# A change to a kernel

A Trainium2 kernel in raw Bass. Each change is traced through the code before it is run; then its result is given, and at the end why.

## The inputs

From the reference program:

~~~python
kernel_name = 'mk_xattn_seq_d2_seqx_r4_9b0c7c'
~~~

The reference program's inputs, by name, type and shape:

~~~text
x: float32 [16, 256, 256]
ctx_1024: float32 [16, 77, 256]
mask_BxS_ff1: float32 [16, 256]
L0_xattn_sa_wq: float32 [256, 256]
L0_xattn_sa_wk: float32 [256, 256]
L0_xattn_sa_wv: float32 [256, 256]
L0_xattn_sa_wo: float32 [256, 256]
L0_xattn_ca_wq: float32 [256, 256]
L0_xattn_ca_wk: float32 [256, 256]
L0_xattn_ca_wv: float32 [256, 256]
L0_xattn_ca_wo: float32 [256, 256]
L0_xattn_ff_w1: float32 [1024, 256]
L0_xattn_ff_b1: float32 [1024]
L0_xattn_ff_w2: float32 [256, 1024]
L0_xattn_ff_b2: float32 [256]
L0_xattn_ln1_g: float32 [256]
L0_xattn_ln1_b: float32 [256]
L0_xattn_ln2_g: float32 [256]
L0_xattn_ln2_b: float32 [256]
L0_xattn_ln3_g: float32 [256]
L0_xattn_ln3_b: float32 [256]
L1_xattn_Wq: float32 [256, 256]
L1_xattn_bq: float32 [256]
L1_xattn_Wk: float32 [256, 256]
L1_xattn_bk: float32 [256]
L1_xattn_Wv: float32 [256, 256]
L1_xattn_bv: float32 [256]
L1_xattn_Wg: float32 [512, 256]
L1_xattn_bg: float32 [256]
~~~

## The kernel

This version passes the check below. Parts that the changes do not touch are left out, as marked.

~~~python
from contextlib import ExitStack
import concourse.bass as bass
from concourse import mybir
F32 = mybir.dt.float32
F32R = mybir.dt.float32r
BF16 = mybir.dt.bfloat16
I32 = mybir.dt.int32
ACT = mybir.ActivationFunctionType
ALU = mybir.AluOpType
AX = mybir.AxisListType
P = 128
B = 16
S = 256
# ... lines 14 to 19 left out
QT = S // P
# ... lines 21 to 23 left out
G = 4
SCALE = 1.0 / 16.0
MASK = -1e10
# ... lines 27 to 53 left out
def mm3(pe, out, a, b, kts, start=True, stop=True):
    last = None
    seq = [(kt, x, y) for kt in kts for x, y in ((0, 0), (1, 0), (0, 1))]
    for n, (kt, x, y) in enumerate(seq):
        last = pe.matmul(out, a(x, kt), b(y, kt), start=start and n == 0, stop=stop and n == len(seq) - 1)
    return last
def setup_constants(nc, sem, t):
    zeroed, made = sem("const_zeroed"), sem("const_made")
    with nc.Block() as block:
        @block.gpsimd
        def _(pool):
            nc.gpsimd.memset(t.ident[:], 0.0).then_inc(zeroed, 1)
            nc.gpsimd.memset(t.identb[:], 0.0).then_inc(zeroed, 1)
            nc.gpsimd.memset(t.maskb[:], 0.0).then_inc(zeroed, 1)
            pool.wait_ge(zeroed, 3)
            for m in (t.ident, t.identb):
                nc.gpsimd.affine_select(out=m[:], in_=m[:], compare_op=ALU.not_equal, fill=1.0, base=0,
                                        pattern=[[-1, P]], channel_multiplier=1).then_inc(made, 1)
            nc.gpsimd.affine_select(out=t.maskb[:], in_=t.maskb[:], compare_op=ALU.is_ge, fill=MASK, base=0,
                                    pattern=[[0, G], [-1, P]], channel_multiplier=1).then_inc(made, 1)
def context_products(nc, ctx, sem, t, a, sw, d):
    sb = lambda n, s, ty: ctx.enter_context(nc.sbuf_tensor("x_" + n, s, ty))
    ps = lambda n: ctx.enter_context(nc.psum_tensor("x_" + n, [P, 512], F32))
# ... lines 77 to 83 left out
    raw = {n: spare(KT * CT + KT * D * i, D) if i < 11 else sb("raw_" + n, [P, KT, D], F32)[:] for i, n in enumerate(names)}
# ... lines 85 to 98 left out
    rowf, row = sb("rowf", [1, 2 * D], F32), sb("row", [1, 2, 2 * D], F32R)
# ... lines 100 to 118 left out
    with nc.Block() as block:
        @block.sync
        def _(sp):
            src = a["ctxT"].rearrange("(k p) c -> p k c", p=P)
            for i, (c0, cn) in enumerate(CCH):
# ... lines 124 to 155 left out
        def _(pe):
            mt = nc.tensor.matmul
            def plain(out, a_, b_, start=True, stop=True):
                for kt in range(KT):
                    last = mt(out, a_(kt), b_(kt), start=start and kt == 0, stop=stop and kt == KT - 1, skip_group_check=True)
# ... lines 161 to 200 left out
            for c, (c0, cn) in enumerate(CCH):
# ... lines 202 to 217 left out
        def _(act):
# ... lines 219 to 227 left out
            for c, (c0, cn) in enumerate(CCH):
# ... lines 229 to 252 left out
            for c, (c0, cn) in enumerate(CCH):
# ... lines 254 to 271 left out
        def _(dve):
# ... lines 273 to 277 left out
            for c, (c0, cn) in enumerate(CCH):
# ... lines 279 to 294 left out
            nc.vector.tensor_tensor(rowf[:, D:2 * D], vec[0:1, D:2 * D], bgr[:], ALU.add).then_inc(s_rowb, 1)
# ... lines 296 to 299 left out
            for n in range(KT * NC):
# ... lines 301 to 303 left out
                nc.vector.scalar_tensor_tensor(fold[:, c0 // SC:(c0 + cn) // SC, 1, ot, 0:SC], byb(kps[n % 2], 0, cn), colv[:, ot:ot + 1],
                                               f32(fold[:, c0 // SC:(c0 + cn) // SC, 0, ot, 0:SC]), ALU.add, ALU.subtract).then_inc(s_al, 1)
            for c, (c0, cn) in enumerate(CCH):
                dve.wait_ge(s_cb, c + 1)
                nc.vector.tensor_scalar(cbf[:, c0:c0 + cn], kps[c % 2][0:1, 0:cn], cb0[:], SCALE, ALU.add, ALU.mult).then_inc(s_cbf, 1)
            for c, (c0, cn) in enumerate(CCH):
# ... lines 310 to 338 left out
def cross_feed_forward(nc, ctx, sem, t, b1, b2, ln1, ln2, q_dram, d, w1_dram, w2_dram):
    sb = lambda n, s, d: ctx.enter_context(nc.sbuf_tensor("c_" + n, s, d))
    ps = lambda n: ctx.enter_context(nc.psum_tensor("c_" + n, [P, 512], F32))
# ... lines 342 to 353 left out
    nm = [sb(f"nm{i}", [P, P], F32) for i in range(2)]
# ... lines 355 to 373 left out
    s_ps, st_ps, av_ps, hy, qm, down = ps("s"), ps("st"), ps("av"), ps("hy"), ps("qm"), ps("down")
# ... lines 375 to 380 left out
    names = ("z", "zr", "h", "ht", "xh", "xl", "q", "p1", "r1", "p2", "p3", "score", "max", "mt", "mh", "ml", "scoreT", "exp",
             "av", "tr", "rc", "on", "nt", "oh", "ol", "y", "res", "stat", "agg", "dev", "z2", "z2r", "h2", "ht2",
             "kept", "fxh", "fxl", "up", "hh", "hid", "hl", "down", "fres", "fstat", "fagg", "rest_dev", "fdev")
    (s_z, s_zr, s_h, s_ht, s_xh, s_xl, s_q, s_p1, s_r1, s_p2, s_p3, s_s, s_max, s_mt, s_mh, s_ml, s_st, s_exp, s_av, s_tr,
# ... lines 385 to 389 left out
    with nc.Block() as block:
# ... lines 391 to 428 left out
        def _(pe):
            mt = nc.tensor.matmul
# ... lines 431 to 462 left out
            def scores(c, u):
                if not real(c) or u >= US:
                    return
                qt, heads = u // 3, groups[u % 3]
# ... lines 467 to 469 left out
                atleast(pe, s_max, n)
                for i, h in enumerate(heads):
                    last = mt(s_ps[:, i * SC:(i + 1) * SC], sq[c % NSTK][0:KS, h, qt * P:(qt + 1) * P],
                              sk[c % NSTK][0:KS, h, :], start=True, stop=True, skip_group_check=True)
                last.then_inc(s_s, 1)
            def turn_max(c):
# ... lines 476 to 479 left out
                pe.wait_ge(s_max, US * (c + 1))
                pe.wait_ge(s_r1, min(c + 3, B))
                nc.tensor.transpose(qm[:, 0:P], nm[c % 2][:], t.ident[:]).then_inc(s_mt, 1)
            def scores_turned(g):
# ... lines 484 to 491 left out
                for i in range(2):
                    h = 2 * u + i
                    last = mt(st_ps[0:SC, i * S:(i + 1) * S], sk[c % NSTK][:, h, :], sq[c % NSTK][:, h, :],
                              start=True, stop=True, skip_group_check=True)
                last.then_inc(s_st, 1)
            def values(rr):
# ... lines 498 to 504 left out
                for i in range(4):
                    last = mt(av_ps[32 * i:32 * i + 32, ro * S:ro * S + S], vc[c % NSTK][:, 4 * r + i, :],
                              pT[(2 * rr + i // 2) % NPT][:, i % 2 * S:i % 2 * S + S], start=True, stop=True, skip_group_check=True)
# ... lines 508 to 529 left out
            def down_tile(c, m):
# ... lines 531 to 537 left out
                for qt in range(QT):
                    for i, (x, y) in enumerate(((0, 0), (1, 0), (0, 1))):
                        last = mt(down[:, qt * D:(qt + 1) * D], (hh, hl)[x][:, m, qt * P:(qt + 1) * P], w2[y][:, m, :],
                                  start=m == 0 and qt == 0 and i == 0, stop=m == FT - 1 and i == 2, skip_group_check=True)
# ... lines 542 to 651 left out
        def _(dve):
# ... lines 653 to 695 left out
            def maxes(c, u):
                if not real(c) or u >= US:
                    return
                qt, heads = u // 3, groups[u % 3]
# ... lines 700 to 702 left out
                nc.vector.tensor_reduce(nm[c % 2][:, QT * heads[0] + qt:QT * heads[-1] + qt + 1:QT],
                                        s_ps[:, 0:len(heads) * SC].rearrange("p (h k) -> p h k", k=SC),
                                        AX.X, ALU.max, negate=True).then_inc(s_max, 1)
# ... lines 706 to 741 left out
            def residual(c):
# ... lines 743 to 746 left out
                nc.vector.tensor_tensor(r, hy[:].rearrange("p (q d) -> p q d", q=QT), r, ALU.add).then_inc(s_res, 1)
# ... lines 748 to 756 left out
            def hidden(n):
# ... lines 758 to 762 left out
                nc.vector.tensor_scalar(hid[n % NHID][:], up[n % 2][:, 0:S], b1[:, m:m + 1], 0.0, ALU.add, ALU.max).then_inc(s_hid, 1)
            def feed_residual(c):
# ... lines 765 to 769 left out
                nc.vector.tensor_tensor(r, down[:].rearrange("p (q d) -> p q d", q=QT), r, ALU.add).then_inc(s_fres, 1)
# ... lines 771 to 780 left out
            for v in nm:
# ... lines 782 to 826 left out
        def _(pool):
            def shifted_rows(c):
# ... lines 829 to 831 left out
                nc.gpsimd.tensor_tensor(t.res[:, QT * c:QT * c + QT, :], z1[:], ln1[1].unsqueeze(1).broadcast_to([P, QT, D]),
                                        ALU.add).then_inc(s_h, 1)
            def shifted_rows2(c):
# ... lines 835 to 837 left out
                nc.gpsimd.tensor_tensor(t.res[:, QT * c:QT * c + QT, :], z2[:], ln2[1].unsqueeze(1).broadcast_to([P, QT, D]),
                                        ALU.add).then_inc(s_h2, 1)
            def keep(c):
# ... lines 841 to 844 left out
                nc.gpsimd.tensor_tensor(r, r, b2[:].unsqueeze(1).broadcast_to([P, QT, D]), ALU.add).then_inc(s_kept, 1)
# ... lines 846 to 858 left out
                                        ALU.mult).then_inc(s_on, 1)
            def o_low(c):
                if not real(c):
                    return
                pool.wait_ge(s_oh, c + 1)
                atleast(pool, s_y, c)
                nc.gpsimd.tensor_tensor(ol[:], o[:], f32(oh[:]), ALU.subtract).then_inc(s_ol, 1)
            def hidden_low(n):
                c, m = divmod(n, FT)
                if not real(c):
                    return
                pool.wait_ge(s_hid, n + 1)
                nc.gpsimd.tensor_tensor(hl[:, m, :], hid[n % NHID][:], f32(hh[:, m, :]), ALU.subtract).then_inc(s_hl, 1)
            for n, s in slots:
                g = U * n + s
                hidden_low(g - UP_LAG - 2)
                if s == 0:
                    o_low(n - 3)
                if s == 1:
                    scale(n - 2, 0)
                if s == 2:
                    shifted_rows(n + 3)
                if s == 3:
                    shifted_rows2(n - 4)
                if s == 4:
                    part_three(n + 2)
                if s == 5:
                    scale(n - 2, 1)
                if s == 6:
                    keep(n - 5)
def deviation_guess(nc, step, base, mv, v, y, q):
    nc.vector.tensor_scalar(v, mv, D / (D - 1.0), TINY, ALU.mult, ALU.max).then_inc(step, 1)
    nc.vector.wait_ge(step, base + 1)
    nc.vector.tensor_scalar(y.bitcast(I32), v.bitcast(I32), -0.5, ROOT_BITS, ALU.mult, ALU.add).then_inc(step, 1)
    nc.vector.wait_ge(step, base + 2)
    nc.vector.scalar_tensor_tensor(q, y, ROOT_SLOPE, y, ALU.mult, ALU.mult).then_inc(step, 1)
def deviation_refine(nc, step, base, v, y, q, w):
    nc.vector.wait_ge(step, base + 3)
    nc.vector.tensor_tensor(q, q, v, ALU.mult).then_inc(step, 1)
    nc.vector.wait_ge(step, base + 4)
    nc.vector.scalar_tensor_tensor(y, q, ROOT_SHIFT, y, ALU.add, ALU.mult).then_inc(step, 1)
    nc.vector.wait_ge(step, base + 5)
    nc.vector.scalar_tensor_tensor(q, y, -0.5, y, ALU.mult, ALU.mult).then_inc(step, 1)
    nc.vector.tensor_tensor(w, v, y, ALU.mult).then_inc(step, 1)
def deviation_invert(nc, step, base, v, q, w, out):
    nc.vector.wait_ge(step, base + 7)
    nc.vector.tensor_tensor(q, q, v, ALU.mult).then_inc(step, 1)
    nc.vector.wait_ge(step, base + 8)
    nc.vector.scalar_tensor_tensor(w, q, 1.5, w, ALU.add, ALU.mult).then_inc(step, 1)
    nc.vector.wait_ge(step, base + 9)
    nc.vector.tensor_scalar(w, w, 1.0, EPS, ALU.mult, ALU.add).then_inc(step, 1)
    nc.vector.wait_ge(step, base + 10)
    nc.vector.reciprocal(out, w).then_inc(step, 1)
def reciprocal_deviation(nc, step, base, mv, v, y, q, w, out):
    deviation_guess(nc, step, base, mv, v, y, q)
    deviation_refine(nc, step, base, v, y, q, w)
    deviation_invert(nc, step, base, v, q, w, out)
def self_attention(nc, ctx, sem, t, wq, wk, wv, wo, x_dram, xT_dram, qk_dram):
    sb = lambda n, s, d: ctx.enter_context(nc.sbuf_tensor("a_" + n, s, d))
    ps = lambda n, c: ctx.enter_context(nc.psum_tensor("a_" + n, [P, c], F32))
    KX = KS + 2
    PAIR_OF_ONES = 1.0 + 0x3F80 / 2.0 ** 23
    U = 12
    NU = U * B
    NSTK, NPT, NVP = 4, 6, 4
    ST_LAG, EXP_LAG, SEL_LAG, AV_LAG = 20, 21, 22, 25
    x = t.x
    xh = [sb(f"xh{i}", [P, KT, S], F32R) for i in range(2)]
    xl = [sb(f"xl{i}", [P, KT, S], F32R) for i in range(2)]
    parts = [sb(f"parts{i}", [P, 2, 3, KT, S], BF16) for i in range(2)]
    rest = sb("rest", [P, 2 * KT, S], F32)
    sq = [sb(f"sq{i}", [KX, H, S], BF16) for i in range(NSTK)]
    sk = [sb(f"sk{i}", [KX, H, S], BF16) for i in range(NSTK)]
    vpad = [sb(f"vpad{i}", [P, QT, H, 2 * DH], F32) for i in range(NVP)]
    nm = [sb(f"nm{i}", [P, P], F32) for i in range(2)]
    mT = [sb(f"mT{i}", [64, P], BF16) for i in range(2)]
    pT = [sb(f"pT{i}", [P, 512], F32) for i in range(NPT)]
    tr = [sb(f"tr{i}", [P, 512], F32) for i in range(2)]
    rc = [sb(f"rc{i}", [P, 16], F32) for i in range(2)]
    on = [sb(f"on{i}", [P, 8, 2, DH], F32) for i in range(2)]
# ... lines 939 to 944 stand in the diff
    misc = ps("misc", 1024)
    bank0, bank1 = misc[:, 0:512], misc[:, 512:1024]
    x_loaded = [sem("x_loaded") for _ in range(2)]
    res_loaded = [sem("res_loaded") for _ in range(2)]
    stored = [sem("parts_stored") for _ in range(2)]
    stacked = [sem("stacked") for _ in range(NSTK)]
    shifted = [sem("shift_rows") for _ in range(2)]
    raw_loaded = sem("a_next_weights")
    nm_made, sk_ones, v_ones = sem("a_max_zeroed"), sem("a_stack_ones"), sem("a_value_ones")
    names = ("xh", "xl", "qk", "p1", "r1", "p2", "p3", "v", "vev", "score", "max", "mt", "mh", "ml", "scoreT", "exp", "sel",
             "av", "tr", "rc", "on", "nt", "oh", "ol", "y", "res", "stat", "agg", "wh", "wl", "root")
    (s_xh, s_xl, s_qk, s_p1, s_r1, s_p2, s_p3, s_v, s_vev, s_s, s_max, s_mt, s_mh, s_ml, s_st, s_exp, s_sel, s_av, s_tr, s_rc,
     s_on, s_nt, s_oh, s_ol, s_y, s_res, s_stat, s_agg, s_wh, s_wl, s_root) = (sem("a_" + n) for n in names)
    slots = [(n, s) for n in range(-3, B + 5) for s in range(U)]
    real = lambda b: 0 <= b < B
    def score_unit(u):
        if u < 4:
            return 0, range(4 * u, 4 * u + 4), P
        return 1, range(2 * (u - 4), 2 * (u - 4) + 2), S
    def turned_unit(u):
        r, i = divmod(u, 3)
        if i < 2:
            return 0, range(4 * r + 2 * i, 4 * r + 2 * i + 2), 0
        return 1, range(4 * r, 4 * r + 4), P
    with nc.Block() as block:
        @block.sync
        def _(sp):
            def load_x(c):
                atleast(sp, s_xl, c - 1)
                sp.dma_start(x[c % 2][:], xT_dram[c].rearrange("(k p) s -> p k s", p=P)).then_inc(x_loaded[c % 2], 16)
            def store_parts(c):
                sp.wait_ge(s_p3, c + 1)
                sp.dma_start(qk_dram[c].rearrange("w t (p x) -> p (w t) x", p=P),
                             parts[c % 2][:].rearrange("p w t k s -> p (w t) (k s)")).then_inc(stored[c % 2], 16)
            def load_stacks(c):
                sp.wait_ge(stored[c % 2], 16 * (c // 2 + 1))
                atleast(sp, s_st, U * (c - NSTK + 1))
                q, k, done = sq[c % NSTK], sk[c % NSTK], stacked[c % NSTK]
                src = qk_dram[c].rearrange("w t (d x) -> w t d x", d=DH)
                row = 0
                for term, n in ((0, 3), (1, 2), (2, 1)):
                    sp.dma_start(q[row:row + n * DH].rearrange("r h s -> r (h s)"),
                                 src[0, term].unsqueeze(1).broadcast_to([DH, n, H * S])).then_inc(done, 16)
                    sp.dma_start(k[row:row + n * DH].rearrange("r h s -> r (h s)"),
                                 src[1, 0:n].rearrange("t d x -> d t x")).then_inc(done, 16)
                    row += n * DH
            for n in range(-2, B):
                if real(n + 4):
                    load_x(n + 4)
                if real(n + 2):
                    store_parts(n + 2)
                    load_stacks(n + 2)
                    if n == 4:
                        for w, src in t.next_weights:
                            sp.dma_start(w[:], src).then_inc(raw_loaded, 16)
                    sp.dma_start(t.res[:, QT * (n + 2):QT * (n + 2) + QT, :], x_dram[n + 2]).then_inc(res_loaded[n % 2], 16)
        @block.tensor
        def _(pe):
            mt = nc.tensor.matmul
            def scores(g):
                c, u = divmod(g, U)
                if not real(c):
                    return
                qt, heads, w = score_unit(u)
                if u == 0:
# ... lines 1010 to 1020 stand in the diff
                    return
                pe.wait_ge(s_max, U * (c + 1))
                pe.wait_ge(s_vev, min(c + 3, B))
                nc.tensor.transpose(bank0[:, 0:P], nm[c % 2][:], t.ident[:]).then_inc(s_mt, 1)
            def scores_turned(g):
                c, u = divmod(g, U)
                if not real(c):
                    return
                kt, heads, q0 = turned_unit(u)
                w = S - q0
                if g == 0:
                    pe.wait_ge(sk_ones, NSTK)
                if u == 0:
                    pe.wait_ge(shifted[c % 2], 16 * (c // 2 + 1))
                atleast(pe, s_exp, g - 1)
                for i, h in enumerate(heads):
                    last = mt(st_ps[g % 2][:, i * w:(i + 1) * w], sk[c % NSTK][:, h, kt * P:(kt + 1) * P],
                              sq[c % NSTK][:, h, q0:S], start=True, stop=True, skip_group_check=True)
                last.then_inc(s_st, 1)
            def values(rr):
                c, r = divmod(rr, 4)
                if not real(c):
                    return
                j, ro = divmod(r, 2)
                if rr == 0:
                    pe.wait_ge(v_ones, NVP)
                pe.wait_ge(s_sel, 3 * rr + 3)
                if r == 0:
                    pe.wait_ge(s_vev, c + 1)
                if ro == 0:
                    atleast(pe, s_tr, 2 * (c - 1) + j + 1)
                col = ro * S
                for i in range(4):
                    mt(av_ps[j][32 * i:32 * i + 32, col:col + S], vpad[c % NVP][:, 0, 4 * r + i, :],
                       pT[(3 * rr + i // 2) % NPT][:, i % 2 * S:i % 2 * S + S], start=True, stop=False, skip_group_check=True)
                for i in range(4):
                    last = mt(av_ps[j][32 * i:32 * i + 32, col + P:col + S], vpad[c % NVP][:, 1, 4 * r + i, :],
                              pT[(3 * rr + 2) % NPT][:, i * P:(i + 1) * P], start=False, stop=True, skip_group_check=True)
                last.then_inc(s_av, 1)
            def project_qk(c, i):
                if not real(c):
                    return
                if i == 0:
                    pe.wait_ge(s_xl, c + 1)
                    atleast(pe, s_vev, c)
                    atleast(pe, s_ml, c - 2)
                    atleast(pe, s_res, c - 5)
                w, ot = divmod(i, 2)
                last = mm3(nc.tensor, misc[:, i * S:(i + 1) * S], lambda a, kt: (wq, wk)[w][a][:, kt, ot * P:(ot + 1) * P],
                           lambda a, kt: (xh, xl)[a][c % 2][:, kt, :], range(KT))
                if i == 3:
                    last.then_inc(s_qk, 1)
            def project_v(c, kt_):
                if not real(c):
                    return
                if kt_ == 0:
                    pe.wait_ge(s_r1, c + 1)
                last = mm3(nc.tensor, bank0[:, kt_ * D:(kt_ + 1) * D], lambda a, kt: (xh, xl)[a][c % 2][:, kt, kt_ * P:(kt_ + 1) * P],
                           lambda a, kt: wv[a][:, kt, :], range(KT))
                if kt_ == 1:
                    last.then_inc(s_v, 1)
            def project_out(c, qt):
                if not real(c):
                    return
                if qt == 0:
                    pe.wait_ge(s_ol, c + 1)
                    pe.wait_ge(s_r1, min(c + 6, B))
                    atleast(pe, s_res, c)
                last = mm3(nc.tensor, bank1[:, qt * D:(qt + 1) * D], lambda a, kt: (oh, ol)[a][:, kt, qt * P:(qt + 1) * P],
                           lambda a, kt: wo[a][:, kt, :], range(KT))
                if qt == 1:
                    last.then_inc(s_y, 1)
            for n, s in slots:
                g = U * n + s
                scores(g)
                if s >= 10:
                    project_out(n - 3, s - 10)
                if s == 1:
                    turn_max(n - 1)
                if 3 <= s < 7:
                    project_qk(n + 2, s - 3)
                if s in (9, 10):
                    project_v(n + 2, s - 9)
                scores_turned(g - ST_LAG)
                if (g - AV_LAG) % 3 == 0:
                    values((g - AV_LAG) // 3)
        @block.scalar
        def _(act):
            def x_high(c):
                if not real(c):
                    return
                atleast(act, x_loaded[c % 2], 16 * (c // 2))
                atleast(act, s_v, c - 1)
                nc.scalar.activation(xh[c % 2][:], x[c % 2][:], ACT.Copy).then_inc(s_xh, 1)
            def part_one(c):
                if not real(c):
                    return
                act.wait_ge(s_qk, c + 1)
                atleast(act, stored[c % 2], 16 * (c // 2))
                nc.scalar.activation(parts[c % 2][:, :, 0, :, :], misc[:].rearrange("p (w k s) -> p w k s", w=2, k=KT),
                                     ACT.Copy).then_inc(s_p1, 1)
            def spread_v(c):
                if not real(c):
                    return
                act.wait_ge(s_v, c + 1)
                atleast(act, s_av, 4 * (c - NVP + 1))
                nc.scalar.activation(vpad[c % NVP][:, :, :, 0:DH], bank0.rearrange("p (k h d) -> p k h d", k=QT, d=DH),
                                     ACT.Copy).then_inc(s_vev, 1)
            def shift_high(c):
                if not real(c):
                    return
                act.wait_ge(s_mt, c + 1)
                atleast(act, shifted[c % 2], 16 * (c // 2))
                nc.scalar.activation(mT[c % 2][0:2 * H], bank0[0:2 * H, 0:P], ACT.Copy).then_inc(s_mh, 1)
            def shift_rows(c):
                if not real(c):
                    return
                act.wait_ge(s_ml, c + 1)
                act.dma_start(sq[c % NSTK][KS:KX].rearrange("r h s -> r (h s)"), mT[c % 2][:]).then_inc(shifted[c % 2], 16)
            def exps(g):
                if not real(g // U):
                    return
                act.wait_ge(s_st, g + 1)
                atleast(act, s_av, (g - NPT) // 3 + 1)
                nc.scalar.activation(pT[g % NPT][:], st_ps[g % 2][:], ACT.Exp).then_inc(s_exp, 1)
            def o_high(c):
                if not real(c):
                    return
                act.wait_ge(s_nt, 2 * (c + 1))
                atleast(act, s_y, c)
                nc.scalar.activation(oh[:], o[c % 2][:], ACT.Copy).then_inc(s_oh, 1)
            def next_weight_high(i):
                act.wait_ge(raw_loaded, 16 * 2)
                nc.scalar.activation(t.next_split[i][0][:], t.next_weights[i][0][:], ACT.Copy, scale=t.next_scale[i]).then_inc(s_wh, 1)
            x_high(0)
            x_high(1)
            for n, s in slots:
                if s == 2:
                    shift_high(n - 1)
                exps(U * n + s - EXP_LAG)
                if s == 1:
                    o_high(n - 3)
                if s == 3:
                    shift_rows(n - 1)
                if s == 7:
                    part_one(n + 2)
                if n == 10 and s in (4, 10):
                    next_weight_high(s // 10)
                if s == 9 and n >= -1:
                    x_high(n + 3)
                if s == 11:
                    spread_v(n + 2)
        @block.vector
        def _(dve):
            def maxes(g):
                c, u = divmod(g, U)
                if not real(c):
                    return
                qt, heads, w = score_unit(u)
# ... lines 1180 to 1188 stand in the diff
                dve.wait_ge(s_mh, c + 1)
                nc.vector.tensor_tensor(mT[c % 2][2 * H:4 * H], bank0[0:2 * H, 0:P], mT[c % 2][0:2 * H], ALU.subtract).then_inc(s_ml, 1)
            def remainder(c):
                if not real(c):
                    return
                dve.wait_ge(s_p1, c + 1)
                atleast(dve, s_p3, c)
                nc.vector.tensor_tensor(rest[:].rearrange("p (w k) s -> p w k s", w=2),
                                        misc[:].rearrange("p (w k s) -> p w k s", w=2, k=KT),
                                        parts[c % 2][:, :, 0, :, :], ALU.subtract).then_inc(s_r1, 1)
            def turn_av(c, j):
                if not real(c):
                    return
                dve.wait_ge(s_av, 4 * c + 2 * j + 2)
                atleast(dve, s_on, 2 * (c - 1) + j + 1)
                nc.vector.transpose(tr[j][:], av_ps[j][:]).then_inc(s_tr, 1)
                dve.wait_ge(s_tr, 2 * c + j + 1)
                nc.vector.reciprocal(rc[j][:], tr[j][:].rearrange("p (a r) -> p a r", r=32)[:, :, DH]).then_inc(s_rc, 1)
            def turn_back(c, j):
                if not real(c):
                    return
                dve.wait_ge(s_on, 2 * c + j + 1)
                atleast(dve, s_oh, c - 1)
                atleast(dve, s_ol, c - 1)
                nc.vector.transpose(o[c % 2][:, j, :], on[j][:].rearrange("p q o d -> p (q o d)")).then_inc(s_nt, 1)
            def residual(c):
                if not real(c):
                    return
                dve.wait_ge(s_y, c + 1)
                dve.wait_ge(res_loaded[c % 2], 16 * (c // 2 + 1))
                r = t.res[:, QT * c:QT * c + QT, :]
                nc.vector.tensor_tensor(r, bank1.rearrange("p (q d) -> p q d", q=QT), r, ALU.add).then_inc(s_res, 1)
            def moments(c, qt):
                if not real(c):
                    return
                n = QT * c + qt
                dve.wait_ge(s_res, c + 1)
                atleast(dve, s_agg, n)
                nc.vector.bn_stats(stat[:], t.res[:, n, :]).then_inc(s_stat, 1)
                dve.wait_ge(s_stat, n + 1)
                nc.vector.bn_aggr(t.mv[:, n, :], stat[:]).then_inc(s_agg, 1)
            def next_weight_low(i):
                dve.wait_ge(s_wh, i + 1)
                nc.vector.scalar_tensor_tensor(t.next_split[i][1][:], t.next_weights[i][0][:], t.next_scale[i], f32(t.next_split[i][0][:]),
                                               ALU.mult, ALU.subtract).then_inc(s_wl, 1)
            for v in nm:
                nc.vector.memset(v[:], 0.0).then_inc(nm_made, 1)
            dve.wait_ge(nm_made, 2)
            for n, s in slots:
                if s == 0:
                    residual(n - 4)
                maxes(U * n + s)
                if s == 2:
                    shift_low(n - 1)
                if s == 1:
                    turn_back(n - 3, 1)
                if s == 3:
                    moments(n - 4, 0)
                if s == 4:
                    moments(n - 4, 1)
                if n == 10 and s in (6, 11):
                    next_weight_low(s // 11)
                if n == B and s == 9:
                    n12 = QT * (B - 4)
                    dve.wait_ge(s_agg, n12)
                    reciprocal_deviation(nc, s_root, 0, t.mv[:, 0:n12, 1], *(x[:, 0:n12] for x in t.stats), t.rstd[:, 0:n12])
                if s == 5:
                    turn_av(n - 2, 0)
                if s == 7:
                    remainder(n + 2)
                if n == -2 and s >= 8:
                    nc.vector.memset(sk[s - 8][KS:KX].bitcast(F32), PAIR_OF_ONES).then_inc(sk_ones, 1)
                if s == 8:
                    turn_back(n - 2, 0)
                if s == 11:
                    turn_av(n - 2, 1)
        @block.gpsimd
        def _(pool):
            def x_low(c):
                if not real(c):
# ... lines 1269 to 1283 left out
            def causal(g):
# ... lines 1285 to 1287 left out
                kt, heads, q0 = turned_unit(u)
                pool.wait_ge(s_exp, g + 1)
                v = pT[g % NPT][:].rearrange("p (h q) -> p h q", h=len(heads))[:, :, 0:P]
                nc.gpsimd.affine_select(out=v, in_=v, compare_op=ALU.is_ge, fill=0.0, base=0,
                                        pattern=[[0, len(heads)], [1, P]], channel_multiplier=-1).then_inc(s_sel, 1)
# ... lines 1293 to 1324 left out
def gated_attention(nc, ctx, sem, t, d, ln, out):
    sb = lambda n, s, ty: ctx.enter_context(nc.sbuf_tensor("g_" + n, s, ty))
    gamma, beta = ln
    ps = lambda n, c: ctx.enter_context(nc.psum_tensor("g_" + n, [P, c], F32))
# ... lines 1329 to 1349 left out
    (s_nmr, s_half, s_onef, s_one, s_pad, s_z, s_zg, s_h, s_ht, s_xh, s_xl, s_sc, s_max, s_exp, s_rec, s_p, s_pt, s_pth, s_ptl, s_gates, s_xo, s_fact, s_gated, s_fin) = (sem("g_" + n) for n in names)
# ... lines 1351 to 1356 left out
    with nc.Block() as block:
# ... lines 1358 to 1376 left out
        def _(pe):
            mt = nc.tensor.matmul
# ... lines 1379 to 1388 left out
            def scores(c):
# ... lines 1390 to 1397 left out
                for qt in range(QT):
# ... lines 1399 to 1401 left out
                    mt(o, one[:], cb[:, c, 0, :], start=False, stop=False)
                    last = mt(o, one[:], cb[:, c, 1, :], start=False, stop=True)
# ... lines 1404 to 1420 left out
            def mix(c):
# ... lines 1422 to 1427 left out
                for qt in range(QT):
                    for i, (x, y) in enumerate(((0, 0), (1, 0), (0, 1))):
                        last = mt(xo[c % 2][:, qt * 2 * D:(qt + 1) * 2 * D], (pth, ptl)[x][:, qt, :], vv[c % ND][:, y, :], start=False, stop=i == 2,
                                  skip_group_check=True)
# ... lines 1432 to 1439 left out
        def _(act):
# ... lines 1441 to 1458 left out
            def exps(c):
                if not real(c):
                    return
                act.wait_ge(s_max, c + 1)
# ... lines 1463 to 1489 left out
        def _(dve):
            def maxes(c):
# ... lines 1492 to 1494 left out
                nc.vector.tensor_reduce(nmax[:], sc[:, 0:QT * SCE].rearrange("p (q k) -> p q k", q=QT)[:, :, 0:SC], AX.X, ALU.max,
                                        negate=True).then_inc(s_max, 1)
# ... lines 1497 to 1514 left out
            def gate_x(c):
# ... lines 1516 to 1519 left out
                nc.vector.scalar_tensor_tensor(gated[c % 2][:], gate[c % 2][:], 1.0, xo[c % 2][:].rearrange("p (q c) -> p q c", q=QT)[:, :, 0:D],
                                               ALU.add, ALU.mult).then_inc(s_gated, 1)
            def finish(c):
# ... lines 1523 to 1527 left out
                for qt in range(QT):
                    n = QT * c + qt
                    last = nc.vector.scalar_tensor_tensor(fin[c % 2][:, qt, :], gated[c % 2][:, qt, :], half_mask[:, n:n + 1], t.res[:, n, :],
                                                          ALU.mult, ALU.add)
# ... lines 1532 to 1546 left out
        def _(pool):
            def scaled(c):
# ... lines 1549 to 1553 left out
                nc.gpsimd.tensor_tensor(t.res[:, QT * c:QT * c + QT, :], z[c % 2][:], beta.unsqueeze(1).broadcast_to([P, QT, D]), ALU.add).then_inc(s_h, 1)
# ... lines 1555 to 1558 left out
def program(nc, a, out):
    with ExitStack() as whole:
        sem = Sems(nc)
        run = sem.stage
        def sb(name, shape, dt, ctx=whole):
            return ctx.enter_context(nc.sbuf_tensor(name, shape, dt))
# ... lines 1565 to 1580 left out
        d.row = nc.dram_tensor("bias_row", (1, 4 * D), F32).ap()
        d.cb = nc.dram_tensor("key_bias", (1, B * 2 * SCE), F32).ap()
        A = lambda n: a["L0_xattn_" + n]
        with ExitStack() as mid:
            t.next_split = [[sb(f"{n}{i}", [P, KT, D], F32R, mid) for i in range(2)] for n in ("ca_wq", "ca_wo")]
            t.next_scale = (SCALE, 1.0)
            with ExitStack() as ctx:
                t.identb, t.maskb = sb("identb", [P, P], BF16, ctx), sb("maskb", [P, G, P], BF16, ctx)
# ... lines 1589 to 1602 left out
def kernel(**inputs):
# ... lines 1604 to 1618 left out
    for n in ("sa_wo", "ca_wo"):
        laid["L0_xattn_" + n] = np.ascontiguousarray(
            laid["L0_xattn_" + n].reshape(KT, 2, G, DH, D).transpose(0, 2, 1, 3, 4).reshape(D, D))
# ... lines 1622 to 1631 left out
~~~

## The check

Each version is built for the chip and then run in the instruction-level simulator with its race detector on. The run must end, and the outputs must be finite and agree with the reference within bounds. A version can fail by a data race, a semaphore race, a deadlock, NaN or inf, wrong values, a read of memory that it has not written, or a refusal by the build. The simulator fills memory that was never written with NaN and refuses most reads of bytes that still belong to an earlier tile.

## Change 1, to the kernel above

~~~diff
--- before.py
+++ after.py
@@ -939,6 +939,7 @@
     o = [sb(f"o{i}", [P, KT, S], F32) for i in range(2)]
     oh, ol = sb("oh", [P, KT, S], F32R), sb("ol", [P, KT, S], F32R)
     stat = sb("stat", [P, 6], F32)
+    masked = [sb(f"masked{i}", [P, G, P], BF16) for i in range(2)]
     s_ps = [ps(f"s{i}", 512) for i in range(2)]
     st_ps = [ps(f"st{i}", 512) for i in range(2)]
     av_ps = [ps(f"av{i}", 512) for i in range(2)]
@@ -1010,11 +1011,12 @@
                     pe.wait_ge(stacked[c % NSTK], 16 * 6 * (c // NSTK + 1))
                 atleast(pe, s_max, g - 1)
                 out = s_ps[g % 2]
-                diag = out[:].rearrange("p (h k) -> p h k", h=len(heads))[:, :, w - P:w]
-                mt(diag, t.identb[:], t.maskb[:, 0:len(heads), :], start=True, stop=False, skip_group_check=True)
+                if qt == 1:
+                    diag = out[:].rearrange("p (h k) -> p h k", h=len(heads))[:, :, w - P:w]
+                    mt(diag, t.identb[:], t.maskb[:, 0:len(heads), :], start=True, stop=False, skip_group_check=True)
                 for i, h in enumerate(heads):
                     last = mt(out[:, i * w:(i + 1) * w], sq[c % NSTK][0:KS, h, qt * P:(qt + 1) * P], sk[c % NSTK][0:KS, h, 0:w],
-                              start=False, stop=True, skip_group_check=True)
+                              start=qt == 0, stop=True, skip_group_check=True)
                 last.then_inc(s_s, 1)
             def turn_max(c):
                 if not real(c):
@@ -1180,9 +1182,15 @@
                 dve.wait_ge(s_s, g + 1)
                 if u == 0:
                     atleast(dve, s_mt, c - 1)
-                nc.vector.tensor_reduce(nm[c % 2][:, QT * heads[0] + qt:QT * heads[-1] + qt + 1:QT],
-                                        s_ps[g % 2][:].rearrange("p (h k) -> p h k", h=len(heads)),
-                                        AX.X, ALU.max, negate=True).then_inc(s_max, 1)
+                if qt == 1:
+                    nc.vector.tensor_reduce(nm[c % 2][:, QT * heads[0] + qt:QT * heads[-1] + qt + 1:QT],
+                                            s_ps[g % 2][:].rearrange("p (h k) -> p h k", h=len(heads)),
+                                            AX.X, ALU.max, negate=True).then_inc(s_max, 1)
+                    return
+                for i, h in enumerate(heads):
+                    last = nc.vector.tensor_tensor_reduce(masked[g % 2][:, i, :], s_ps[g % 2][:, i * P:(i + 1) * P], t.maskb[:, 0, :], -1.0, -MASK, ALU.add,
+                                                          ALU.min, nm[c % 2][:, QT * h:QT * h + 1])
+                last.then_inc(s_max, 1)
             def shift_low(c):
                 if not real(c):
                     return
~~~

### Trace

1. The diff, hunk by hunk.
 - Hunk 1 adds SBUF buffers `masked0` and `masked1`, each `[P, G, P]` BF16 with G = 4, so 4·128·2 = 1024 bytes per partition each.
 - Hunk 2 (`scores`, TensorE) issues the mask matmul only for `qt == 1`. The head matmuls take `start=qt == 0`. It touches the two banks `s_ps[g % 2]`.
 - Hunk 3 (`maxes`, VectorE) keeps `tensor_reduce` for `qt == 1`. For `qt == 0` it issues four `tensor_tensor_reduce` per unit, reading `s_ps[g % 2]` and `t.maskb[:, 0, :]`, writing `masked[g % 2][:, i, :]` and one column of `nm[c % 2]`. Only the last increments `s_max`.

2. Units by hand. `score_unit(u)` gives u = 0..3: qt 0, four heads 4u..4u+3, w = 128. It gives u = 4..11: qt 1, two heads, w = 256. Both fill 4·128 = 2·256 = 512 fp32, which is one 2 KiB bank. For u = 0 head 3 writes columns 384:512, and for u = 11 heads 14 and 15 write 0:256 and 256:512. All shapes stay inside the bank.

3. Does `start=True` on each of four matmuls in one bank destroy an earlier head's result? As the Trainium skill's page on PSUM states, `first_mm` clears the bits over the bank × quadrants, not the data. For u = 0 the four outputs are 0:128, 128:256, 256:384 and 384:512, each written by exactly one matmul with nothing accumulated later. Each overwrites its own columns and the data of the others stays. No sum is lost.

4. For qt = 1, `diag` covers columns 128:256 of each head, with `start=True`. The head matmul has `start=False`: on 0:128 the bits are clear, so it overwrites, and on 128:256 it adds to the mask. This path computes what it did before. The order is one in which u = 4 follows u = 2 in bank 0; its own `diag` start clears the bits left by u = 2.

5. Who else consumes the now unmasked qt = 0 scores? In the printed code `s_ps` is read only in `maxes`. The exponentials come from `st_ps`, and the causal selection is done by GpSimd on `pT`. So only the maximum needs the mask, and the new VectorE instruction adds it.

6. Is the mask the right one? `t.maskb` has `pattern=[[0, G], [-1, P]]`, `channel_multiplier=1`, `is_ge`, fill MASK: the value p − k ≥ 0 keeps 0, else −1e10. Partition p is the query row and k the key within block 0. All four G slices are identical, so `maskb[:, 0, :]` serves every head. Row 0 keeps key 0 only and row 127 keeps all.

7. Arithmetic. The arguments read as scale −1.0, initial value −MASK = 1e10, ALU.add, ALU.min, accumulator destination. With the scale applied to the sum, the elements are −(s + mask): −s where allowed, about 1e10 where masked. The minimum, started from 1e10, is −max over allowed keys, which equals `negate=True` of a maximum. If the scale were applied to the first input alone, the masked keys would give −1e10 and ruin the shift; the skill does not say which. The constants −1.0 and −MASK with `min` fit the first meaning exactly. Rounding in `masked` (BF16) hardly matters, because `masked` is never read.

8. Even a small error in the shift would cancel. `nm` goes through `turn_max`, `mT` and the extra rows of `sq`, so it shifts a query's exponentials alike, and the sum column in `vpad`, inverted in `rc`, divides it out.

9. Destination columns. Previously qt 0 with heads 0..3 wrote columns 0, 2, 4, 6 with step 2. Now `nm[c % 2][:, QT * h:QT * h + 1]` gives 0, 2, 4, 6 for u = 0 and 24, 26, 28, 30 for u = 3. qt 1 writes odd columns. All 32 columns are covered, the rest zeroed by the memset.

10. Operand legality. in0 is in PSUM and in1 in SBUF, so at most one tensor input is from PSUM, which is the limit for VectorE. Outputs are in SBUF, so BF16 is allowed. The accumulator destination is FP32 `[P, 1]`. All three tensor operands are `[128, 128]`. Two SBUF inputs in different quadrants do not occur. An `accum` in low precision is not visible: `nm` is F32.

11. Semaphore counts. `s_max` receives one increment per g: from the last of four for u < 4, from the reduce for u ≥ 4 followed by `return`. After batch 0 the value is 12 = U, so `turn_max` at `U * (c + 1)` still holds; after batch 15 it is 192.

12. Does one increment on the fourth instruction cover the first three? The skill's PSUM page describes the VectorE queue as strict FIFO, and its page on VectorE says that the next op does not start until the pipe empties, while warning that this does not make a same-engine read-after-write safe. No instruction here reads what its neighbours wrote: columns 0, 2, 4, 6 and the slices `masked[..][:, i, :]` are disjoint. For the remote readers, the fourth completes after the earlier ones. `finish` also increments only from the last of two VectorE ops.

13. Reuse of `masked`. Unit g = 0 writes `masked[0]` and g = 2 writes it again. `scores(2)` has `atleast(pe, s_max, 1)`, so PE runs after maxes(0), and `maxes(2)` waits `s_s` ≥ 3. The write-after-write is ordered. From g = 2 to g = 12 (next batch, u = 0) the same chain holds.

14. Bank reuse: `scores(g)` writes bank g % 2 only after `s_max` ≥ g − 1, that is after maxes(g − 2), whose last of four reads has finished. `nm` reuse keeps `atleast(dve, s_mt, c - 1)` at u == 0, before the branch.

15. First VectorE read of `t.maskb`. GpSimd writes it in the block of `setup_constants`. The printed `scores` shows PE reading it with no wait on `made`, so its ordering rests on the block boundary, which is not per engine. Lines 1589 to 1602 are left out.

16. Space. With KX 98, H 16 and KT 2, the stage's printed buffers are: xh, xl 8192; parts 12288; rest 4096; sq, sk 65536; vpad 16384; nm 1024; mT 512; pT 12288; tr 4096; rc 128; on 2048; o 4096; oh, ol 4096; stat 24; sum 134808. With `masked` it is 136856. The outer `t.res` (about 32768), split weights and constants are partly in left-out lines, so the total cannot be formed. It may lie near the limit of 208 KiB, but growth is only 2048 bytes.

17. Weighing. No wait was removed, counts agree, and the new columns and bits come out right. The riskiest new access is the `tensor_tensor_reduce` of `s_ps[g % 2]` into `nm`, closed by `dve.wait_ge(s_s, g + 1)` and `last.then_inc(s_max, 1)`. Residual risk lies in the instruction's scale order and in SBUF space. The forecast is that the version passes.

Verdict before the run: it passes the check (chance of passing: 74 in 100).

### Result

The version passed the check. It also gave the right result on a Trainium2 chip.

## Why change 1 passed

A near version failed with a data race:

~~~text
RaceCondition: Single-core race (core 0)
WRITE(a_masked) without proper synchronization with prior op WRITE(a_masked) which is DVE instruction #66, but this WRITE is only synchronized with DVE instructions through #65.
Prior Instruction I-4908 : DVE TENSOR_TENSOR_REDUCE_ADD_MIN wait:S[a_score_91]>=1 out=[dt.bfloat16@a_masked_set:[[512, 128], [1, 128]], dt.float32@a_nm0_set:[[128, 128], [1, 1]]] in=[dt.float32@a_s0_set:[[512, 128], [1, 128]], dt.bfloat16@maskb_set:[[512, 128], [1, 128]], 10000000000, -1] isa_opcode=174 verify=True op_name=TENSOR_TENSOR_REDUCE_ADD_MIN rd1_en=True subdim=0 shape=CustomDveShape.TTSS imm2=0.0 row=1 perf_max=0 stateful=False 
[cut]
~~~

From that version to this one:

~~~diff
--- before.py
+++ after.py
@@ -940,5 +940,5 @@
     oh, ol = sb("oh", [P, KT, S], F32R), sb("ol", [P, KT, S], F32R)
     stat = sb("stat", [P, 6], F32)
-    masked = sb("masked", [P, G, P], BF16)
+    masked = [sb(f"masked{i}", [P, G, P], BF16) for i in range(2)]
     s_ps = [ps(f"s{i}", 512) for i in range(2)]
     st_ps = [ps(f"st{i}", 512) for i in range(2)]
@@ -1189,5 +1189,5 @@
                     return
                 for i, h in enumerate(heads):
-                    last = nc.vector.tensor_tensor_reduce(masked[:, i, :], s_ps[g % 2][:, i * P:(i + 1) * P], t.maskb[:, 0, :], -1.0, -MASK, ALU.add,
+                    last = nc.vector.tensor_tensor_reduce(masked[g % 2][:, i, :], s_ps[g % 2][:, i * P:(i + 1) * P], t.maskb[:, 0, :], -1.0, -MASK, ALU.add,
                                                           ALU.min, nm[c % 2][:, QT * h:QT * h + 1])
                 last.then_inc(s_max, 1)
~~~

The change could most easily have broken at the new scratch write: four `tensor_tensor_reduce` per qt = 0 unit write `masked`, and nothing reads it. Two writes of the same bytes still need an order.

`scores(g)` waits `atleast(pe, s_max, g - 1)`, which covers maxes 0..g−2. `maxes(g)` waits `s_s` ≥ g+1, so VectorE is ordered only behind maxes(g−2), the distance set by the two score banks. `masked[g % 2]` is rewritten at that same distance: unit 2 reuses the bytes of unit 0 after `s_max` ≥ 1.

The near version had one `masked`. Its unit 1 rewrites the bytes of unit 0, but `scores(1)` needs `s_max` ≥ 0, which is nothing. The message names WRITE against WRITE on `a_masked`. The prior op I-4908 is DVE #66, waiting score ≥ 1, reading `a_s0` and writing `a_nm0`, hence unit 0. Synchronisation reaches only #65. The later write is likely unit 1's first; the message does not print it.

The deciding rule comes from the message: two VectorE writes to the same bytes need an order, by a wait or an explicit drain. The distances come from the code. In the kernel before the change there was no scratch. The `nm` columns are disjoint within a batch, and `atleast(dve, s_mt, c - 1)` guards reuse.

The trace in hindsight. Step 13 decided it: `scores(2)` has `atleast(pe, s_max, 1)` and `maxes(2)` waits `s_s` ≥ 3, so maxes(0) is complete. Step 12 leans on "the next op does not start until the pipe empties"; the VectorE page adds that a next op that is not held starts earlier. The disjoint slices close only the order among the four writes; that the fourth's increment covers the three before it rests on the in-order queue, and the passing run agrees. Its remark on `finish` rests on a left-out increment. Step 7 guessed the scale order; the correct result supports that the scale applies to the sum, and the message shows ADD, MIN, −1 and 10000000000. The space total of step 16 was open; the build settles that it fits. Steps 15 and 16 touch left-out lines. Step 17 named the read of `s_ps[g % 2]` into `nm` as the riskiest new access; the near version shows that it was the write of `masked`.

To carry over. When a change adds a VectorE scratch output, even one never read, compare how many units back the semaphore chain reaches with how many units pass before the same bytes are rewritten: here the chain reaches two back, so one buffer races and two do not.
